# A change to a kernel

A Trainium2 kernel in raw Bass. Each change is traced through the code before it is run; then its result is given, and at the end why.

## The inputs

From the reference program:

~~~python
kernel_name = 'mk_adaln_ffn_d2_seqx_r8_4b042a'
~~~

The reference program's inputs, by name, type and shape:

~~~text
x: float32 [64, 32, 512]
itok_B_0_7: int32 [64]
itok_B_2182_4065: int32 [64]
itok_B_8_3872: int32 [64]
_lenS: int32 [64]
L0_cond_W_sess: float32 [8, 32, 64]
L0_cond_b_sess: float32 [8, 64]
L0_cond_W2: float32 [64, 32]
L0_cond_b2: float32 [32]
L0_ffn_W_base: float32 [512, 512]
L0_ffn_b_base: float32 [512]
L0_ffn_W_router: float32 [8, 512]
L0_ffn_A: float32 [8, 16, 512]
L0_ffn_B: float32 [8, 512, 16]
L1_cond_log_dt: float32 [32]
L1_cond_C: float32 [32, 64, 2]
L1_cond_log_A_real: float32 [32, 64]
L1_cond_A_imag: float32 [32, 64]
L1_cond_D: float32 [32]
L1_ffn_up: float32 [16, 32, 128]
L1_ffn_down: float32 [16, 128, 32]
L1_ffn_perm: int32 [512]
~~~

## The kernel

This version passes the check below. Parts that the changes do not touch are left out, as marked.

~~~python
from contextlib import ExitStack
import concourse.bass as bass
from concourse import mybir
P = 128
ALU = mybir.AluOpType
ACT = mybir.ActivationFunctionType
F32 = mybir.dt.float32
F16 = mybir.dt.float16
BF16 = mybir.dt.bfloat16
I32 = mybir.dt.int32
AX_X = mybir.AxisListType.X
ROUND = 1.5 * 2.0 ** 23
LOG2E = 1.4426950408889634
LN2_HI, LN2_LO = 0.693359375, -2.12194440e-4
EXP_COEFFS = [1 / 5040, 1 / 720, 1 / 120, 1 / 24, 1 / 6, 1 / 2, 1.0]
TWO_PI_PARTS = (6.28125, 1.9340515136718750e-3, 1.2556660176e-6)
HALF_PI = 1.5707963267948966
PI_BELOW = 3.1415925
BIG = 3.0e38
def adaln_ffn_kernel(nc, x, x_steps, sess_id, sess_chan_by4, seq_len, conv_len, w_sess, b_sess, w2, b2, w_base_t, b_base_c,
                     low_router_t, lora_b_t, log_dt, c_ri, log_a_re, a_im, d_skip, up, down, perm_c, perm_h, out):
    B, C, T = x.shape
    NS, _, HID = w_sess.shape
    NE = low_router_t.shape[1] - P
    RANK = P // NE
    NST = a_im.shape[1]
    NH, DH, M = up.shape
    KC = T // P
    NT = B * C // T
    TOK = T
    BPG = P // C
    NG = B // BPG
    GPT = NG // NT
    BPT = B // NT
    PAIRS = BPT // 2
    LR = P + NE
    CPQ = C // 4
    NA = 2
    CPA = C // NA
    TOKA = CPA * B
    HQ = NH // 4
    NQ = 4
    UNITS = NQ * HQ
    EARLY = 22
    AHEAD = 4
    NM = NG // 2
    WARM = 20
    KLEN = T + P
    NI, NJ = 16, 32
    NL = NJ + 2 * NI
    CH = C // 2
    k_rev = nc.dram_tensor("k_rev", [C, 2, KLEN], F16, kind="Internal")
    y_rows = [nc.dram_tensor(f"y_rows{q}", [T, CPQ * B], F32, kind="Internal") for q in range(NQ)]
    x1_rows = nc.dram_tensor("x1_rows", [NA, T, TOKA], F32, kind="Internal")
    out_rows = out.rearrange("a t g h b -> (a t) (g h b)")
    with ExitStack() as ctx:
        def sb(name, shape, dt=F32):
            return ctx.enter_context(nc.sbuf_tensor(name, shape, dt))
        def sem(name):
            return ctx.enter_context(nc.semaphore(name))
# ... lines 61 to 90 left out
        seq_col = sb("seq_col", [P, NG])
        t_row = sb("t_row", [P, T], F16)
        tmask = sb("tmask", [P, 4, T], F16)
# ... lines 94 to 96 left out
        wb_hi = wb[:, 0]
        wb_lo = wb[:, 1].bitcast(BF16)
# ... lines 99 to 125 left out
        wb_t = spare[:, 0:KC * T].rearrange("p (k t) -> p k t", k=KC)
# ... lines 127 to 137 left out
        ks = spare[:, 0:15 * (NST + 1)].rearrange("p (n s) -> p n s", n=15)
        kq = spare[:, 1024:1024 + 4 * NST].rearrange("p (a n) -> p a n", a=4)
        kai = spare[:, 1280:1280 + NST]
# ... lines 141 to 156 left out
        def toep(h, part):
            if h < C // 4:
                t = toep_0[:, h]
            elif h < C // 2:
                t = (ph, turns)[h // 4 - 2].rearrange("p h l -> p (h l)").bitcast(F16)
                t = t.rearrange("p (n two l) -> p n two l", two=2, l=T)[:, h % 4]
            else:
                t = x_sb[:, h - C // 2, :].bitcast(F16).rearrange("p (two l) -> p two l", two=2)
            return t if part is None else t[:, part, :] if part == 0 else t[:, part, :].bitcast(BF16)
        def y_tile(q):
            if q == 2:
                return wb[:, :, :, :].rearrange("p two k t -> p (two k t)").bitcast(F32).rearrange("p (k n) -> p k n", k=KC)
            t = (c0_hi, c0_lo)[q % 3][:, :, :, :].rearrange("p g k n -> p (g k n)").bitcast(F32)
            return t.rearrange("p (k n) -> p k n", k=KC)
        def heads_in(q, j):
            if q < 2:
                return toep_0[:, HQ * q + j].rearrange("p two l -> p (two l)").bitcast(F32)
            t = (ph, turns)[q - 2].rearrange("p h l -> p (h l)")
            return t[:, CPQ * B * j:CPQ * B * (j + 1)]
        def heads_part(u, part):
            t = tmask[:, 2 * (u % 2) + part, :]
            return t if part == 0 else t.bitcast(BF16)
        hid1 = hid0
        def ot(a, j):
            t = tables[:, :] if a else u[:, :, :, :, :].rearrange("p a k h b -> p (a k h b)")
            return t[:, TOKA * j:TOKA * (j + 1)]
        duo = [ctx.enter_context(nc.psum_tensor(f"duo{i}", [P, 2, 512], F32)) for i in range(4)]
        bank = [duo[i // 2][:, i % 2, :] for i in range(8)]
        def cond_banks(m):
            return bank[4:8] if m == 1 else bank[0:4]
        ps_y = bank[0:2]
        def ps_u(v):
            return duo[1 + v % 2] if v < 2 * HQ else duo[(v - 2 * HQ + 1) % 3]
# ... lines 190 to 193 left out
        s_b2 = sem("s_b2")
        s_ct = sem("s_ct")
        s_tu = sem("s_tu")
        s_k4p = sem("s_k4p")
        s_bs = sem("s_bs")
        s_w2 = sem("s_w2")
        s_x = [sem(f"s_x{i}") for i in range(NG)]
        s_wb = sem("s_wb")
        s_ar = sem("s_ar")
        s_bb = sem("s_bb")
        s_kin = sem("s_kin")
        s_kci = sem("s_kci")
        s_cm = sem("s_cm")
        s_wz = sem("s_wz")
        s_all = sem("s_all")
        s_tab = sem("s_tab")
        s_pick = sem("s_pick")
        s_pw = sem("s_pw")
        s_wa = sem("s_wa")
        s_l1 = sem("s_l1")
        s_skd = sem("s_skd")
# ... lines 215 to 217 left out
        s_row = sem("s_row")
        s_wg = [sem(f"s_wg{i}") for i in range(NG)]
        s_wm = sem("s_wm")
        s_ohe = sem("s_ohe")
# ... lines 222 to 239 left out
        s_ka = sem("s_ka")
        s_kra = sem("s_kra")
        s_kpo = sem("s_kpo")
        s_kb = sem("s_kb")
        s_ke = sem("s_ke")
        s_pch = sem("s_pch")
        s_kf = sem("s_kf")
        s_wbl = sem("s_wbl")
        s_k4 = sem("s_k4")
        s_tm = sem("s_tm")
        s_kt = sem("s_kt")
        s_khi = sem("s_khi")
        s_ks = sem("s_ks")
        s_kr = sem("s_kr")
        s_tp = [sem(f"s_tp{i}") for i in range(C // 4)]
        s_xt = [sem(f"s_xt{g}") for g in range(NT)]
        s_uf = sem("s_uf")
        s_cd = sem("s_cd")
        s_yf = sem("s_yf")
# ... lines 259 to 271 left out
        s_dch = sem("s_dch")
# ... lines 273 to 277 left out
        def ring(n):
            return bank[4 + unit[n] % 4]
        def linear_bank(g, i):
            return bank[i] if g == NT - 1 else ring(f"oc{g}{i}")
        def wait_filled(eng, n):
            eng.wait_ge(s_fd[unit[n] % 4], unit[n] // 4 + 1)
        def wait_freed(eng, n):
            eng.wait_ge(s_ff[unit[n] % 4], unit[n] // 4 + 1)
        def wait_free(eng, n):
            if unit[n] >= 4:
                eng.wait_ge(s_ff[unit[n] % 4], unit[n] // 4)
        def filled(ins, n):
            ins.then_inc(s_fd[unit[n] % 4], 1)
        def freed(ins, n):
            ins.then_inc(s_ff[unit[n] % 4], 1)
        def wait_linear(eng, g, i):
            if g == NT - 1:
                eng.wait_ge(s_l3d, i + 1)
            else:
                wait_filled(eng, f"oc{g}{i}")
        def wait_result(eng, g, i):
            if g == NT - 1:
                eng.wait_ge(s_l3f, i + 1)
            else:
                wait_freed(eng, f"oc{g}{i}")
        sess_row = sess_id.rearrange("(one b) -> one b", one=1)
        em1, ex, exm2 = ks[:, 6, 0:NST], ks[:, 7, 0:NST], ks[:, 3, 0:NST]
        sq, er = ks[:, 8, 0:NST], ks[:, 9, 0:NST]
        nr, ni, t1 = ks[:, 10, 0:NST], ks[:, 11, 0:NST], ks[:, 12, 0:NST]
        ar, ai, inv = ks[:, 13, 0:NST], kai[:, :], ks[:, 14, 0:NST]
        block = ctx.enter_context(nc.Block())
        @block.sync
        def _(sp):
            sp.dma_start(sc_all[:, :, :], bass.AP(tensor=sess_chan_by4.tensor, offset=0, ap=[[0, P], [2 * NG, BPG], [1, 2 * NG]])
                         ).then_inc(s_all, 16)
            xg = x.rearrange("(g b) c t -> g (b c) t", b=BPG)
            for i in range(2):
                sp.dma_start(x_sb[:, i, :], xg[i]).then_inc(s_x[i], 16)
            sp.dma_start(sc_w[:, :], bass.AP(tensor=sess_chan_by4.tensor, offset=0, ap=[[2 * NG, BPG], [0, C], [1, 2 * NG]])
                         ).then_inc(s_idx, 16)
            for i in range(2, GPT):
                sp.dma_start(x_sb[:, i, :], xg[i]).then_inc(s_x[i], 16)
            sp.dma_start(kai[:, :], bass.AP(tensor=a_im.tensor, offset=0, ap=[[0, 2], [NST, C], [1, NST]])).then_inc(s_kin, 16)
            sp.dma_start(seq_sb[:, :], seq_len.rearrange("(one b) -> one b", one=1).broadcast_to([P, B])).then_inc(s_seq, 16)
            sp.dma_start(kc[0:C, :, :], c_ri).then_inc(s_kci, 16)
            sp.dma_start(ar_t, low_router_t.rearrange("(k p) n -> p k n", p=P)).then_inc(s_ar, 16)
            for i in range(GPT, 2 * GPT):
                sp.dma_start(x_sb[:, i, :], xg[i]).then_inc(s_x[i], 16)
            sp.dma_start(wb_t, w_base_t.rearrange("(k p) o -> p k o", p=P)).then_inc(s_wb, 16)
            sp.dma_start(b_t, lora_b_t).then_inc(s_wb, 16)
            sp.dma_start(bb_col[:, :], b_base_c).then_inc(s_bb, 16)
            sp.dma_start(clen_sb[:, :], conv_len.rearrange("(one b) -> one b", one=1).broadcast_to([P, B])).then_inc(s_clen, 16)
            sp.dma_start(perm_sb[:, :], perm_c).then_inc(s_l1, 16)
            sp.dma_start(d_sb[:, :], d_skip.rearrange("(one h) -> one h", one=1)).then_inc(s_skd, 16)
            def load_steps(g):
                if g >= 2:
                    sp.wait_ge(s_res[g - 2], 32)
                    sp.wait_ge(s_ul, KC * (g - 1))
                sp.dma_start(u[:, g % 2].rearrange("p k h b -> p k (h b)"),
                             x_steps[g].rearrange("(k p) h b -> p k (h b)", p=P)).then_inc(s_xt[g], 16)
            def store_result(g):
                for i in range(KC):
                    wait_result(sp, g, i)
                for a in range(NA):
                    tok = slice(CPA * BPT * g, CPA * BPT * (g + 1))
                    sp.dma_start(x1_rows[a, :, tok].rearrange("(k p) n -> p k n", p=P),
                                 u[:, g % 2, :, CPA * a:CPA * (a + 1), :].rearrange("p k h b -> p k (h b)")).then_inc(s_res[g], 16)
# ... lines 345 to 362 left out
            def load_toeplitz(g):
                for h in range(CPQ * g, CPQ * (g + 1)):
                    src = bass.AP(tensor=k_rev, offset=2 * h * KLEN, ap=[[1, P], [KLEN, 2], [1, T]])
                    sp.dma_start(toep(h, None), src).then_inc(s_tp[h // 4], 16)
            def store_rows(q):
                for i in range(2):
                    sp.wait_ge(s_yf, CPQ // 2 * q + CPQ // 4 * (i + 1))
                    tok = slice(CPQ * B // 2 * i, CPQ * B // 2 * (i + 1))
                    sp.dma_start(y_rows[q][:, tok].rearrange("(k p) n -> p k n", p=P), y_tile(q)[:, :, tok]).then_inc(s_ys[q], 16)
            sp.wait_ge(s_wbl, 1)
            load_toeplitz(0)
            load_toeplitz(1)
            sp.wait_ge(s_hd, 2 * NG)
            store_result(2)
            load_toeplitz(2)
# ... lines 378 to 384 left out
        def _(pool):
# ... lines 386 to 390 left out
            nc.gpsimd.iota(ramp[:, :], [[-1, NE]], base=NE, channel_multiplier=0,
                           allow_small_or_imprecise_dtypes=True).then_inc(s_cst, 1)
            nc.gpsimd.memset(ident[:, :], 0.0).then_inc(s_idn, 1)
            pool.wait_ge(s_idn, 1)
            nc.gpsimd.affine_select(out=ident[:, :], in_=ident[:, :], compare_op=ALU.not_equal, fill=1.0, base=0,
                                    pattern=[[-1, P]], channel_multiplier=1).then_inc(s_idn, 1)
            nc.gpsimd.iota(t_row[:, :], [[1, T]], base=0, channel_multiplier=0, allow_small_or_imprecise_dtypes=True).then_inc(s_z0, 1)
            pool.wait_ge(s_row, 1)
            def session_weights(i):
                nc.gpsimd.indirect_dma_start(
                    out=w_raw[:, i, :], out_offset=None, in_=w_sess.rearrange("e c h -> (e c) h"),
                    in_offset=bass.IndirectOffsetOnAxis(ap=row_w[:, i:i + 1], axis=0)).then_inc(s_wg[i], 16)
            pool_chain = [0]
            def then(ins):
                pool_chain[0] += 1
                ins.then_inc(s_pch, 1)
                pool.wait_ge(s_pch, pool_chain[0])
            G = nc.gpsimd
            def kernel_phases():
                pool.wait_ge(s_kra, 1)
                turns_of, left, part_of = ks[:, 4, 0:NST], ks[:, 5, 0:NST], ks[:, 3, 0:NST]
                then(G.tensor_scalar(turns_of, kim, 1.0 / (4 * HALF_PI), ROUND, ALU.mult, ALU.add))
                then(G.tensor_scalar(turns_of, turns_of, ROUND, None, ALU.subtract))
                src = kim
                for part in TWO_PI_PARTS:
                    then(G.tensor_scalar(part_of, turns_of, part, None, ALU.mult))
                    then(G.tensor_tensor(left, src, part_of, ALU.subtract))
                    src = left
                G.tensor_scalar(left, left, -PI_BELOW, PI_BELOW, ALU.max, ALU.min).then_inc(s_ka, 1)
            def kernel_poles():
                then(G.tensor_scalar(ar, ke[:, 0:NST], -1.0, None, ALU.mult))
                then(G.tensor_tensor(inv, ar, ar, ALU.mult))
                then(G.tensor_tensor(t1, ai, ai, ALU.mult))
                then(G.tensor_tensor(inv, inv, t1, ALU.add))
                G.tensor_scalar(inv, inv, 0.5, None, ALU.mult).then_inc(s_kpo, 1)
            def kernel_gain():
                pool.wait_ge(s_kb, 1)
                pool.wait_ge(s_kci, 16)
                pool.wait_ge(s_ke, 1)
                lo = slice(0, C)
                zr, zi = kq[:, 0, :], kq[:, 1, :]
                ei = zi[lo]
                cr, ci = kc[lo, :, 0], kc[lo, :, 1]
                then(G.tensor_tensor(zi, ex, ksin[:, 0, :], ALU.mult))
                then(G.tensor_tensor(sq, ksin[:, 1, :], ksin[:, 1, :], ALU.mult))
                then(G.tensor_tensor(sq, sq, exm2, ALU.mult))
                G.tensor_tensor(zr, sq, ex, ALU.add)
                then(G.tensor_tensor(er[lo], sq[lo], em1[lo], ALU.add))
                then(G.tensor_tensor(nr[lo], cr, er[lo], ALU.mult))
                then(G.tensor_tensor(t1[lo], ci, ei, ALU.mult))
                then(G.tensor_tensor(nr[lo], nr[lo], t1[lo], ALU.subtract))
                then(G.tensor_tensor(ni[lo], cr, ei, ALU.mult))
                then(G.tensor_tensor(t1[lo], ci, er[lo], ALU.mult))
                then(G.tensor_tensor(ni[lo], ni[lo], t1[lo], ALU.add))
                then(G.tensor_tensor(t1[lo], nr[lo], ar[lo], ALU.mult))
                then(G.tensor_tensor(er[lo], ni[lo], ai[lo], ALU.mult))
                then(G.tensor_tensor(t1[lo], t1[lo], er[lo], ALU.add))
                then(G.tensor_tensor(sq[lo], nr[lo], ai[lo], ALU.mult))
                then(G.tensor_tensor(er[lo], ni[lo], ar[lo], ALU.mult))
                then(G.tensor_tensor(sq[lo], sq[lo], er[lo], ALU.subtract))
                G.tensor_tensor(kq[lo, 2, :], t1[lo], inv[lo], ALU.mult)
                G.tensor_tensor(kq[lo, 3, :], sq[lo], inv[lo], ALU.mult).then_inc(s_k4, 1)
            def result_lo(g, i):
                pool.wait_ge(s_uf, KC * g + i + 1)
                b = slice(BPT * g, BPT * (g + 1))
                nc.gpsimd.tensor_tensor(u_lo[:, i, :, b], u[:, g % 2, i], u_hi[:, i, :, b], ALU.subtract).then_inc(s_ul, 1)
            def later_mask(n):
                pool.wait_ge(s_ct, n - 3)
                nc.gpsimd.tensor_scalar(tmask[:, n % 4, :], t_row[:, :], seq_col[:, n:n + 1], None, ALU.is_lt).then_inc(s_tm, 1)
            for i in range(4, 8):
                session_weights(i)
            kernel_phases()
            kernel_poles()
            for n in range(4, 6):
                later_mask(n)
            for i in range(8, 10):
                session_weights(i)
            for n in range(6, 8):
                later_mask(n)
            for i in range(10, 12):
                session_weights(i)
            kernel_gain()
            for i in range(12, NG):
                session_weights(i)
            nc.gpsimd.memset(zeros[:, :, :], 0.0).then_inc(s_z0, 1)
            for g in range(NT):
                for i in range(KC - (g == NT - 1)):
                    result_lo(g, i)
                    if g < 2 and i == 2:
                        for n in range(4 * g + 8, 4 * g + 12):
                            later_mask(n)
            pool.wait_ge(s_yrow, 1)
            def gather(q):
                pool.wait_ge(s_ys[q], 32)
                for j in range(HQ):
                    nc.gpsimd.indirect_dma_start(
                        out=heads_in(q, j), out_offset=None, in_=y_rows[q][:, :],
                        in_offset=bass.IndirectOffsetOnAxis(ap=yrow_sb[:, j:j + 1], axis=0)).then_inc(s_yg[HQ * q + j], 16)
            def gather_x1(a):
                if a == 0:
                    pool.wait_ge(s_ul, NT * KC)
                    for g in range(NT):
                        pool.wait_ge(s_res[g], 32)
                for j in range(HQ):
                    nc.gpsimd.indirect_dma_start(
                        out=ot(a, j), out_offset=None, in_=x1_rows[:, :, :].rearrange("a t n -> (a t) n"),
                        in_offset=bass.IndirectOffsetOnAxis(ap=orow_sb[:, a, j:j + 1], axis=0)).then_inc(s_xr[HQ * a + j], 16)
            def put_rows(a):
                for j in range(HQ):
                    pool.wait_ge(s_oe, HQ * (2 * a + 1) + j + 1)
                    nc.gpsimd.indirect_dma_start(
                        out=out_rows, out_offset=bass.IndirectOffsetOnAxis(ap=orow_sb[:, a, j:j + 1], axis=0),
                        in_=ot(a, j), in_offset=None).then_inc(s_out, 16)
            gather(0)
            gather_x1(0)
# ... lines 506 to 509 left out
            for a in range(NA):
                put_rows(a)
            pool.wait_ge(s_out, 16 * NA * HQ)
        @block.scalar
        def _(act):
            act.dma_start(w_tab[:, :, :], w_sess.rearrange("(k e) c h -> (e c) k h", k=2)).then_inc(s_tab, 16)
            act.dma_start(sid_e[:, :], sess_row.broadcast_to([NS, B])).then_inc(s_bs, 16)
            act.dma_start(bs_sb[:, :], b_sess).then_inc(s_bs, 16)
            act.dma_start(kz[:, 0:NST], bass.AP(tensor=log_a_re.tensor, offset=0, ap=[[0, 2], [NST, C], [1, NST]])).then_inc(s_kin, 16)
            act.dma_start(kz[:, NST:NST + 1], bass.AP(tensor=log_dt.tensor, offset=0, ap=[[0, 2], [1, C], [1, 1]])).then_inc(s_kin, 16)
            act.dma_start(b2_col[:, :], bass.AP(tensor=b2.tensor, offset=0, ap=[[0, BPG], [1, C], [1, 1]])).then_inc(s_b2, 16)
            for i in range(2):
                act.dma_start(w2_sb[HID * i:HID * (i + 1), :], w2).then_inc(s_w2, 16)
            def gelu(m, r):
                act.wait_ge(s_hd, 4 * m + r + 1)
                if m >= 2 and r == 0:
                    act.wait_ge(s_hu, 2 * (m - 1))
                nc.scalar.activation(hid0[:, (4 * m + r) % 8, :], cond_banks(m)[r][:, :], ACT.Gelu,
                                     bias=bias_h[:, 4 * m + r:4 * m + r + 1]).then_inc(s_hg, 1)
            def cond_hi(n):
                g, i = n // GPT, n % GPT
                act.wait_ge(s_tu, n + 1)
                if g >= 2 and i == 0:
                    wait_filled(act, f"oc{g - 2}{KC - 1}")
                nc.scalar.copy(c0_hi[:, g % 2, :, P * i:P * (i + 1)],
                               cond_banks(n // 2)[2 + n % 2][:, :].rearrange("p (k n) -> p k n", k=KC)).then_inc(s_ch, 1)
            def spread(g):
                act.wait_ge(s_rd, g + 1)
                nc.scalar.activation(rs[:, 3, :], rs[:, 2, :], ACT.Tanh, scale=0.5).then_inc(s_rt, 1)
            def turned_hi(g):
                wait_filled(act, f"hw{g}")
                if g >= 1:
                    wait_linear(act, g - 1, KC - 1)
                nc.scalar.copy(hwt_hi[:, :], ring(f"hw{g}")[:, :]).then_inc(s_hwt, 1)
            def result_hi(g, i):
                wait_result(act, g, i)
                nc.scalar.copy(u_hi[:, i, :, BPT * g:BPT * (g + 1)], u[:, g % 2, i]).then_inc(s_uf, 1)
            def kernel_hi():
                act.wait_ge(s_kd, 2)
                for half in range(2):
                    nc.scalar.copy(k_half[:, CH * half:CH * (half + 1), 0, :],
                                   bank[half][0:NI, :].rearrange("p (h j) -> p h j", j=NJ)).then_inc(s_khi, 1)
            def kernel_turns():
                act.wait_ge(s_ka, 1)
                nc.scalar.activation(ex, kre, ACT.Tanh, scale=0.5)
                nc.scalar.activation(ksin[:, 0, :], ks[:, 5, 0:NST], ACT.Sin)
                nc.scalar.activation(ksin[:, 1, :], ks[:, 5, 0:NST], ACT.Sin, scale=0.5).then_inc(s_kb, 1)
            act.wait_ge(s_wz, 1)
            nc.scalar.activation(tiny[:, :], warm[0:1, 0:1], ACT.Gelu)
            act.wait_ge(s_b2, 16)
            act.wait_ge(s_bh, 1)
            for m in range(2):
                for r in range(4):
                    gelu(m, r)
            act.wait_ge(s_ar, 16)
            nc.scalar.copy(ar_hi[:, :, :], ar_t).then_inc(s_wh, 1)
            for n in range(2):
                cond_hi(n)
            act.wait_ge(s_wb, 32)
            nc.scalar.copy(wb_hi[:, :, :], wb_t).then_inc(s_wh, 1)
            for r in range(4):
                gelu(2, r)
            for n in range(2, 4):
                cond_hi(n)
            nc.scalar.copy(b_hi[:, :], b_t).then_inc(s_wh, 1)
            kernel_turns()
            for g in range(NT - 1):
                m = 2 * g + 2
                if g == 2:
                    for j in range(2):
                        cond_hi(2 * m + j)
                    spread(g)
                    kernel_hi()
                    turned_hi(g)
                    gelu(m + 1, 0)
                else:
                    spread(g)
# ... lines 587 to 604 left out
            act.wait_ge(s_l1, 48)
            act.wait_ge(s_tu, NG)
            nc.scalar.copy(up_hi, up_sb[:, :, :]).then_inc(s_uph, 1)
            for v in range(2 * UNITS):
# ... lines 609 to 613 left out
        def _(dve):
            V = nc.vector
            chain = [0]
            def link(ins):
                chain[0] += 1
                ins.then_inc(s_dch, 1)
                dve.wait_ge(s_dch, chain[0])
# ... lines 621 to 643 left out
            dve.wait_ge(s_idx, 16)
            V.tensor_scalar(row_w[:, :], sc_w[:, 0:NG], float(C), chan_of_p[:, 0:1], ALU.mult, ALU.add).then_inc(s_row, 1)
            V.tensor_scalar(quad_hot[:, :], quad_iota[:, :], quad_of_p[:, 0:1], None, ALU.is_equal)
            V.tensor_scalar(cmask[:, :], sc_w[:, NG:2 * NG], chan_of_p[:, 0:1], None, ALU.is_gt).then_inc(s_cm, 1)
            dve.wait_ge(s_bs, 32)
            V.tensor_scalar(onehot_e[:, :, :].rearrange("e j (m r) -> e j m r", r=BPG), sid_e[:, :].rearrange("e (m j r) -> e j m r", j=2, r=BPG), p_col[0:NS, 0:1], None,
                            ALU.is_equal).then_inc(s_ohe, 1)
            def picked_weights(i):
                dve.wait_ge(s_pw, i + 1)
                V.tensor_copy(w_raw[:, 2 * i:2 * i + 2, :], bank[5 + i][:, 2 * HID * i:2 * HID * (i + 1)].rearrange("p (n h) -> p n h", h=HID)
                              ).then_inc((s_wa, s_wm)[i], (1, 2)[i])
            def exp_range(dst_p, dst_scale, z, tmp_k, tmp_r):
                link(V.tensor_scalar(tmp_k, z, LOG2E, ROUND, ALU.mult, ALU.add))
                link(V.tensor_scalar(tmp_k, tmp_k, ROUND, -126.0, ALU.subtract, ALU.max))
                link(V.scalar_tensor_tensor(tmp_r, tmp_k, -LN2_HI, z, ALU.mult, ALU.add))
                link(V.scalar_tensor_tensor(tmp_r, tmp_k, -LN2_LO, tmp_r, ALU.mult, ALU.add))
                V.tensor_scalar(dst_scale, tmp_k, 127.0, 2.0 ** 23, ALU.add, ALU.mult)
                link(V.tensor_scalar(dst_p, tmp_r, EXP_COEFFS[0], None, ALU.mult))
            def exp_steps(dst_p, tmp_r, coeffs):
                for c in coeffs:
                    link(V.scalar_tensor_tensor(dst_p, dst_p, c, tmp_r, ALU.add, ALU.mult))
            N1 = NST + 1
            def kernel_rates():
                dve.wait_ge(s_kin, 48)
                exp_range(ks[:, 2, 0:N1], ksc[:, 0:N1], kz[:, :], ks[:, 0, 0:N1], ks[:, 1, 0:N1])
                exp_steps(ks[:, 2, 0:N1], ks[:, 1, 0:N1], EXP_COEFFS[1:4])
                picked_weights(1)
                exp_steps(ks[:, 2, 0:N1], ks[:, 1, 0:N1], EXP_COEFFS[4:])
                link(V.scalar_tensor_tensor(ke[:, :], ks[:, 2, 0:N1], 1.0, ksc[:, 0:N1].bitcast(F32), ALU.add, ALU.mult))
                dt = ke[:, NST:N1]
                for i, v in enumerate((1.0, float(NJ))):
                    V.memset(stride_re[C * i:C * (i + 1), :], -v)
                    ins = V.memset(stride_im[C * i:C * (i + 1), :], (1.0, -1.0)[i] * v)
                link(ins)
                V.tensor_scalar(kre, ke[:, 0:NST], dt, stride_re[:, 0:1], ALU.mult, ALU.mult)
                V.tensor_scalar(kim, kai[:, :], dt, stride_im[:, 0:1], ALU.mult, ALU.mult).then_inc(s_kra, 1)
            def kernel_decays():
                dve.wait_ge(s_kpo, 1)
                link(V.reciprocal(inv, inv))
                dve.wait_ge(s_kb, 1)
                link(V.tensor_scalar(exm2, ex, -1.0, 1.0, ALU.mult, ALU.add))
                link(V.reciprocal(exm2, exm2))
                link(V.scalar_tensor_tensor(em1, ex, 2.0, exm2, ALU.mult, ALU.mult))
                link(V.tensor_scalar(ex, em1, 1.0, None, ALU.add))
                V.tensor_scalar(exm2, ex, -2.0, None, ALU.mult).then_inc(s_ke, 1)
            def weights(n):
                dve.wait_ge(s_wg[n], 16)
                V.tensor_scalar(w_raw[:, n, :], w_raw[:, n, :], cmask[:, n:n + 1], None, ALU.mult).then_inc(s_wm, 1)
            def steps_mask(n):
                link(V.tensor_scalar(tmask[:, n % 4, :], t_row[:, :], seq_col[:, n:n + 1], None, ALU.is_lt))
            def cond_masked(n):
                dve.wait_ge(s_hu, n + 1)
                if n >= 2:
                    dve.wait_ge(s_tu, n - 1)
                if n >= 4:
                    dve.wait_ge(s_tm, n - 3)
                V.scalar_tensor_tensor(c_t[:, n % 2, :], cond_banks(n // 2)[n % 2][:, :], b2_col[:, 0:1], tmask[:, n % 4, :],
                                       ALU.add, ALU.mult).then_inc(s_ct, 1)
            def cond_lo(n):
                g, i = n // GPT, n % GPT
                dve.wait_ge(s_ch, n + 1)
                V.tensor_tensor(c0_lo[:, g % 2, :, P * i:P * (i + 1)],
                                cond_banks(n // 2)[2 + n % 2][:, :].rearrange("p (k n) -> p k n", k=KC),
                                c0_hi[:, g % 2, :, P * i:P * (i + 1)], ALU.subtract).then_inc(s_cl, 1)
            def turned_lo(g):
                dve.wait_ge(s_hwt, g + 1)
                ins = V.tensor_tensor(hwt_lo[:, :], ring(f"hw{g}")[:, :], hwt_hi[:, :], ALU.subtract)
                freed(ins, f"hw{g}")
            def low_rank(g, i):
                return ring(f"lr{g}{i}")
            def wide(a):
                return a.unsqueeze(2).broadcast_to([P, GPT, NE])
            ramps = ramp[:, :].unsqueeze(1).broadcast_to([P, GPT, NE])
            def top(logits, m, first, hot):
                link(V.tensor_reduce(rs[:, m, :], logits, AX_X, ALU.max))
                link(V.tensor_tensor(rt[:, 0], logits, wide(rs[:, m, :]), ALU.is_equal))
                link(V.tensor_tensor(rt[:, 0], rt[:, 0], ramps, ALU.mult))
                link(V.tensor_reduce(rs[:, first, :], rt[:, 0], AX_X, ALU.max))
                link(V.tensor_tensor(rt[:, hot], ramps, wide(rs[:, first, :]), ALU.is_equal))
            def route_first(g):
                for i in range(2):
                    wait_filled(dve, f"lr{g}{i}")
                    link(V.tensor_copy(lg[:, 2 * i:2 * i + 2, :],
                                       low_rank(g, i)[:, 0:2 * LR].rearrange("p (s n) -> p s n", n=LR)[:, :, P:LR]))
                top(lg[:, :, :], 0, 4, 1)
            def route_second(g):
                link(V.scalar_tensor_tensor(rt[:, 2], rt[:, 1], -BIG, lg[:, :, :], ALU.mult, ALU.add))
                link(V.tensor_reduce(rs[:, 1, :], rt[:, 2], AX_X, ALU.max))
                V.tensor_tensor(rs[:, 2, :], rs[:, 0, :], rs[:, 1, :], ALU.subtract).then_inc(s_rd, 1)
                link(V.tensor_tensor(rt[:, 0], rt[:, 2], wide(rs[:, 1, :]), ALU.is_equal))
                link(V.tensor_tensor(rt[:, 0], rt[:, 0], ramps, ALU.mult))
                link(V.tensor_reduce(rs[:, 5, :], rt[:, 0], AX_X, ALU.max))
                link(V.tensor_tensor(rt[:, 3], ramps, wide(rs[:, 5, :]), ALU.is_equal))
            def route_weights(g):
                dve.wait_ge(s_rt, g + 1)
                V.tensor_scalar(rs[:, 6, :], rs[:, 3, :], 1.0, None, ALU.add)
                link(V.tensor_scalar(rs[:, 7, :], rs[:, 3, :], -1.0, 1.0, ALU.mult, ALU.add))
                V.tensor_tensor(rt[:, 1], rt[:, 1], wide(rs[:, 6, :]), ALU.mult)
                link(V.tensor_tensor(rt[:, 3], rt[:, 3], wide(rs[:, 7, :]), ALU.mult))
                link(V.tensor_tensor(rt[:, 4], rt[:, 1], rt[:, 3], ALU.add))
                if g >= 1:
                    wait_filled(dve, f"hw{g - 1}")
                for i in range(2):
                    ins = V.tensor_tensor(
                        hw[:, 2 * i:2 * i + 2, :].rearrange("p s (e r) -> p s e r", e=NE),
                        low_rank(g, i)[:, 0:2 * LR].rearrange("p (s n) -> p s n", n=LR)[:, :, 0:P].rearrange("p s (e r) -> p s e r", e=NE),
                        rt[:, 4, 2 * i:2 * i + 2, :].unsqueeze(3).broadcast_to([P, 2, NE, RANK]), ALU.mult)
                    freed(ins, f"lr{g}{i}")
            def times(dst_re, dst_im, src, zre, zim, shape):
                n = 1
                for d in shape:
                    n *= d
                tmp = [prods[:, i, 0:2 * n].rearrange("p (c h l) -> p c h l", c=2, h=shape[0]) for i in range(2)]
                V.tensor_tensor(tmp[0], src, zre.unsqueeze(1).unsqueeze(3).broadcast_to([P, 2, *shape]), ALU.mult)
                link(V.tensor_tensor(tmp[1], src, zim.unsqueeze(1).unsqueeze(3).broadcast_to([P, 2, *shape]), ALU.mult))
                V.tensor_tensor(dst_re, tmp[0][:, 0], tmp[1][:, 1], ALU.subtract)
                return V.tensor_tensor(dst_im, tmp[0][:, 1], tmp[1][:, 0], ALU.add)
            def square(k):
                z = squares[:, k]
                link(times(squares[:, k + 1, 0, :].unsqueeze(2), squares[:, k + 1, 1, :].unsqueeze(2), z.unsqueeze(3),
                           z[:, 0, :], z[:, 1, :], (C, 1)))
            def doubled(k):
                m = 1 << k
                both = powers[:, :, 1:3].rearrange("p c g h l -> p c (g h) l")
                z = squares[:, k]
                link(times(both[:, 0, :, NI - 2 * m:NI - m], both[:, 1, :, NI - 2 * m:NI - m], both[:, :, :, NI - m:NI],
                           z[:, 0, :], z[:, 1, :], (C, m)))
            def kernel_bases():
                V.memset(powers[:, 0, 1, :, NI - 1], 1.0)
                V.memset(powers[:, 1, 1, :, NI - 1], 0.0)
                dve.wait_ge(s_k4p, 1)
                V.tensor_copy(squares[:, 0], bank[0][:, 0:2 * C].rearrange("p (c h) -> p c h", c=2))
                V.tensor_copy(powers[:, :, 2, :, NI - 1], bank[0][:, 2 * C:3 * C].rearrange("p (c h) -> p c h", c=2)).then_inc(s_kf, 1)
            def kernel_upper():
                dve.wait_ge(s_skd, 16)
                V.tensor_copy(skip_row[:, :, NJ - 1], d_sb[:, :])
                square(3)
                z = squares[:, 4]
                times(powers[:, 0, 0], powers[:, 1, 0], powers[:, :, 1], z[:, 0, 0:CH], z[:, 1, 0:CH], (CH, NI)).then_inc(s_kt, 1)
            def kernel_lo():
                for half in range(2):
                    dve.wait_ge(s_khi, half + 1)
                    V.tensor_tensor(k_half[:, CH * half:CH * (half + 1), 1, :].bitcast(BF16),
                                    bank[half][0:NI, :].rearrange("p (h j) -> p h j", j=NJ),
                                    k_half[:, CH * half:CH * (half + 1), 0, :], ALU.subtract).then_inc(s_ks, 1)
            def result(g, i):
                if i == 0:
                    dve.wait_ge(s_xt[g], 16)
                wait_linear(dve, g, i)
                v = u[:, g % 2, i]
                ins = V.scalar_tensor_tensor(v, linear_bank(g, i)[:, :].rearrange("p (b s) -> p s b", s=C), bb_col[:, i:i + 1], v,
                                             ALU.add, ALU.add)
                if g == NT - 1:
                    ins.then_inc(s_l3f, 1)
                else:
                    freed(ins, f"oc{g}{i}")
            def set_rows():
                dve.wait_ge(s_l1, 48)
                V.tensor_scalar(yrow_sb[:, :], perm_sb[:, :], P - 1, None, ALU.bitwise_xor)
                for a in range(NA):
                    last = V.tensor_scalar(orow_sb[:, a, :], perm_sb[:, :], float(T * a), None, ALU.add)
                last.then_inc(s_yrow, 1)
# ... lines 806 to 818 left out
            dve.wait_ge(s_wh, 1)
            V.tensor_tensor(ar_lo[:, :, :], ar_t, ar_hi[:, :, :], ALU.subtract).then_inc(s_wl, 1)
            for n in range(4, 6):
                weights(n)
            cond_lo(0)
            cond_lo(1)
            for n in range(2, 4):
                steps_mask(n)
            cond_masked(2)
            cond_masked(3)
            dve.wait_ge(s_wh, 2)
            V.tensor_tensor(wb_lo[:, :, :], wb_t, wb_hi[:, :, :], ALU.subtract).then_inc(s_wbl, 1)
            cond_lo(2)
            cond_lo(3)
            for n in range(6, 8):
                weights(n)
            dve.wait_ge(s_wh, 3)
            V.tensor_tensor(b_lo[:, :], b_t, b_hi[:, :], ALU.subtract).then_inc(s_wl, 1)
            dve.wait_ge(s_bb, 16)
            for g in range(NT - 1):
                m = 2 * g + 2
                route_first(g)
                for j in range(2):
                    cond_masked(2 * m + j)
                if g == 0:
                    kernel_decays()
                if g == 2:
                    kernel_upper()
                route_second(g)
                for j in range(2):
                    cond_lo(2 * m + j)
                route_weights(g)
                if g == 1:
                    doubled(1)
                    square(2)
                if g == 2:
                    kernel_lo()
                turned_lo(g)
                if g == 1:
                    doubled(2)
                result(g, 0)
                if g == 2:
                    result(g, 1)
                    result(g, 2)
                for j in range(2):
                    cond_masked(2 * (m + 1) + j)
                if g < 2:
                    result(g, 1)
                    result(g, 2)
                if g < NT - 2:
                    for n in range(2 * m + 4, 2 * m + 6):
                        weights(n)
                for j in range(2):
                    cond_lo(2 * (m + 1) + j)
                if g == 0:
                    kernel_bases()
                if g < NT - 2:
                    for n in range(2 * m + 6, 2 * m + 8):
                        weights(n)
                result(g, 3)
                if g == 0:
                    dve.wait_ge(s_kf, 1)
                    square(0)
                    doubled(0)
                    square(1)
                if g == 1:
                    doubled(3)
                    set_rows()
                if g == 2:
                    dve.wait_ge(s_clen, 16)
                    V.tensor_tensor(lmask[:, :, :], rstep_of[:, :].unsqueeze(2).broadcast_to([P, KC, B]),
                                    clen_sb[:, :].unsqueeze(1).broadcast_to([P, KC, B]), ALU.is_lt)
            route_first(NT - 1)
            route_second(NT - 1)
# ... lines 893 to 898 left out
            V.tensor_tensor(u_lo[:, KC - 1, :, last:B], u[:, (NT - 1) % 2, KC - 1], u_hi[:, KC - 1, :, last:B],
                            ALU.subtract).then_inc(s_ul, 1)
            def conv_out(n):
                q, j = n // (CPQ // 2), n % (CPQ // 2)
                if q == 3 and j == 0:
                    dve.wait_ge(s_ys[0], 32)
                dve.wait_ge(s_cd, 2 * (n + 1))
                v = y_tile(q)[:, :, 2 * B * j:2 * B * (j + 1)].rearrange("p k (c b) -> p c k b", c=2)
                V.tensor_tensor(v, ps_y[n % 2][:, :].rearrange("p (c k b) -> p c k b", c=2, k=KC),
                                lmask[:, :, :].unsqueeze(1).broadcast_to([P, 2, KC, B]), ALU.mult).then_inc(s_yf, 1)
            def heads_out(m):
                a, half, j = m // (2 * HQ), m // HQ % 2, m % HQ
                if half == 0:
                    dve.wait_ge(s_xr[HQ * a + j], 16)
                dve.wait_ge(s_od, m + 1)
                v = ot(a, j).rearrange("p (g h b) -> p h g b", g=NT, h=CPA)[:, CPQ * half:CPQ * (half + 1)]
                V.tensor_tensor(v, ps_o[m % 2][:, :].rearrange("p (h g b) -> p h g b", h=CPQ, g=NT), v, ALU.add).then_inc(s_oe, 1)
            def heads_split(u):
                dve.wait_ge(s_yg[u], 16)
                if u >= 2:
                    dve.wait_ge(s_ud, 4 * (u - 1))
                y = heads_in(u // HQ, u % HQ)
                link(V.tensor_copy(heads_part(u, 0), y))
                V.tensor_tensor(heads_part(u, 1), y, heads_part(u, 0), ALU.subtract).then_inc(s_sp, 1)
            dve.wait_ge(s_uph, 1)
            V.tensor_tensor(up_lo, up_sb[:, :, :], up_hi, ALU.subtract).then_inc(s_upl, 1)
            for n in range(EARLY // 2 - 1):
                conv_out(n)
# ... lines 927 to 944 left out
        def _(pe):
            mm = nc.tensor.matmul
            def first(m):
                for n in (2 * m, 2 * m + 1):
                    pe.wait_ge(s_x[n], 16)
                if m == 0:
                    pe.wait_ge(s_wa, 1)
                else:
                    pe.wait_ge(s_wm, 2 * m)
                if m == 1:
                    pe.wait_ge(s_bh, 1)
                if m == 2:
                    pe.wait_ge(s_cl, 2)
                if m >= 3:
                    pe.wait_ge(s_cl, 2 * m)
                if m == 4:
                    pe.wait_ge(s_kf, 1)
                if m == 7:
                    pe.wait_ge(s_ks, 2)
                for r in range(BPG):
                    rows = slice(C * r, C * (r + 1))
                    for j in range(2):
                        last = mm(cond_banks(m)[r][HID * j:HID * (j + 1), :], w_raw[rows, 2 * m + j, :], x_sb[rows, 2 * m + j, :],
                                  start=True, stop=True)
                    last.then_inc(s_hd, 1)
            def second(m):
                pe.wait_ge(s_hg, 4 * m + 4)
                if m == 0:
                    pe.wait_ge(s_w2, 32)
                for j in range(2):
                    rows = slice(HID * j, HID * (j + 1))
                    for r in range(BPG):
                        last = mm(cond_banks(m)[j][C * r:C * (r + 1), :], w2_sb[rows, :], hid0[rows, (4 * m + r) % 8, :],
                                  start=True, stop=True)
                    last.then_inc(s_hu, 1)
            def turned(m):
                for j in range(2):
                    pe.wait_ge(s_ct, 2 * m + j + 1)
                    for k in range(KC):
                        last = nc.tensor.transpose(cond_banks(m)[2 + j][:, P * k:P * (k + 1)], c_t[:, j, P * k:P * (k + 1)], ident[:, :])
                    last.then_inc(s_tu, 1)
            def low_rank(g, i):
                wait_free(pe, f"lr{g}{i}")
                if g == 0 and i == 0:
                    pe.wait_ge(s_ct, 3)
                    pe.wait_ge(s_wl, 1)
                acc = ring(f"lr{g}{i}")
                for s in range(2):
                    pe.wait_ge(s_cl, GPT * g + 2 * i + s + 1)
                    tok = slice(P * (2 * i + s), P * (2 * i + s + 1))
                    for k in range(KC):
                        for c, w in ((c0_hi, ar_hi), (c0_hi, ar_lo), (c0_lo, ar_hi)):
                            last = mm(acc[:, LR * s:LR * (s + 1)], c[:, g % 2, k, tok], w[:, k, :],
                                      start=(k == 0 and c is c0_hi and w is ar_hi), stop=(k == KC - 1 and c is c0_lo))
                filled(last, f"lr{g}{i}")
            def low_rank_turned(g):
                for i in range(2):
                    wait_freed(pe, f"lr{g}{i}")
                wait_free(pe, f"hw{g}")
                for s in range(GPT):
                    last = nc.tensor.transpose(ring(f"hw{g}")[:, P * s:P * (s + 1)], hw[:, s, :], ident[:, :])
                filled(last, f"hw{g}")
            def linear_base(g, i, ks):
                acc = linear_bank(g, i)
                if 0 in ks:
                    if g < NT - 1:
                        wait_free(pe, f"oc{g}{i}")
                    if g == 0 and i == 0:
                        pe.wait_ge(s_wbl, 1)
                for k in ks:
                    for w, c in ((wb_hi, c0_hi), (wb_hi, c0_lo), (wb_lo, c0_hi)):
                        mm(acc[:, :], w[:, k, P * i:P * (i + 1)], c[:, g % 2, k, :],
                           start=(k == 0 and w is wb_hi and c is c0_hi), stop=False, skip_group_check=True)
            def linear_lora(g, i):
                if i == 0:
                    wait_freed(pe, f"hw{g}")
                    pe.wait_ge(s_wl, 2)
                for w, h in ((b_hi, hwt_hi), (b_hi, hwt_lo), (b_lo, hwt_hi)):
                    last = mm(linear_bank(g, i)[:, :], w[:, P * i:P * (i + 1)], h[:, :], start=False, stop=(w is b_lo),
                              skip_group_check=True)
                if g == NT - 1:
                    last.then_inc(s_l3d, 1)
                else:
                    filled(last, f"oc{g}{i}")
# ... lines 1029 to 1056 left out
            def session_products(i):
                pe.wait_ge(s_pick, i + 1)
                if i == 0:
                    pe.wait_ge(s_tab, 16)
                for n in (2 * i, 2 * i + 1):
                    for k in range(2):
                        last = mm(bank[5 + i][:, HID * n:HID * (n + 1)], pick[:, n, k, :], w_tab[:, k, :], start=(k == 0), stop=(k == 1))
                last.then_inc(s_pw, 1)
# ... lines 1065 to 1068 left out
            last.then_inc(s_bm, 1)
            first(0)
            session_products(1)
            first(1)
            second(0)
            pe.wait_ge(s_idn, 2)
            turned(0)
            second(1)
            first(2)
            low_rank(0, 0)
            turned(1)
            for g in range(NT - 1):
                m = 2 * g + 2
                if g >= 1:
                    low_rank(g, 0)
                    first(m)
                low_rank(g, 1)
                linear_base(g, 0, (0,))
                second(m)
                linear_base(g, 0, (1, 2, 3))
                turned(m)
                linear_base(g, 1, range(KC))
                if g < 2:
# ... lines 1092 to 1125 left out
            def conv_acc(h):
                return ps_y[(h // 2) % 2][:, KC * B * (h % 2):KC * B * (h % 2 + 1)]
            def conv_ahead(h):
                pe.wait_ge(s_tp[h // 4], 64)
                for part in range(2):
                    for d in range(1, KC):
                        block_d = slice(P * (KC - 1 - d), P * (KC - d))
                        mm(conv_acc(h)[:, B * d:KC * B], toep(h, part)[:, block_d], u_hi[:, 0:KC - d, h, :],
                           start=(h % 2 == 0 and d == 1 and part == 0), stop=False, skip_group_check=True)
# ... lines 1135 to 1179 left out
            def falls(u):
                pe.wait_ge(s_ug, 2 * (u + 1))
                if u >= 2:
                    pe.wait_ge(s_oe, u - 1)
                for i in range(4):
                    last = mm(ps_o[u % 2][DH * i:DH * (i + 1), :], down_sb[:, 4 * (u % HQ) + i, :], hid1[:, (4 * u + i) % 8, :],
                              start=True, stop=True)
                last.then_inc(s_od, 1)
# ... lines 1188 to 1208 left out
def kernel(**inputs):
# ... lines 1210 to 1242 left out
    for name, a in laid_out.items():
        a = _np.ascontiguousarray(a)
        arrays[f"in_{name}"] = a
        args.append(nc.dram_tensor(f"in_{name}", a.shape, _mybir.dt.from_np(a.dtype), kind="ExternalInput").ap())
    batches, channels, steps = v["x"].shape
    res = nc.dram_tensor("out_dram", (2, steps, 4, channels // 2, batches // 4), _mybir.dt.float32, kind="ExternalOutput").ap()
# ... lines 1249 to 1252 left out
~~~

## The check

Each version is built for the chip and then run in the instruction-level simulator with its race detector on. The run must end, and the outputs must be finite and agree with the reference within bounds. A version can fail by a data race, a semaphore race, a deadlock, NaN or inf, wrong values, a read of memory that it has not written, or a refusal by the build. The simulator fills memory that was never written with NaN and refuses most reads of bytes that still belong to an earlier tile. The race detector takes semaphore waits and drains, with what follows from them, as order. Queue order serves between TensorE's matmuls and transposes, except in the row-tile case below; on another engine it does not order a compute instruction's write after an earlier compute instruction's read, whatever the distance. It also counts as data races, when nothing orders them, two engines on one PSUM bank and 32-partition quadrant, reads included; two matmuls from different row tiles of one tiling mode into one bank and quadrant; and two Pool instructions in which different Q7 cores both read or both write the same 16 partitions, the cores being counted from each operand's start partition. A wait on an engine's compute instruction covers its earlier compute instructions. Most reads of SBUF or PSUM bytes last written under another tensor's name are refused, padding included.

## Change 1, to the kernel above

~~~diff
--- before.py
+++ after.py
@@ -202,6 +202,7 @@
         s_ar = sem("s_ar")
         s_bb = sem("s_bb")
         s_kin = sem("s_kin")
+        s_kai = sem("s_kai")
         s_kci = sem("s_kci")
         s_cm = sem("s_cm")
         s_wz = sem("s_wz")
@@ -246,7 +247,6 @@
         s_kf = sem("s_kf")
         s_wbl = sem("s_wbl")
         s_k4 = sem("s_k4")
-        s_tm = sem("s_tm")
         s_kt = sem("s_kt")
         s_khi = sem("s_khi")
         s_ks = sem("s_ks")
@@ -317,7 +317,7 @@
                          ).then_inc(s_idx, 16)
             for i in range(2, GPT):
                 sp.dma_start(x_sb[:, i, :], xg[i]).then_inc(s_x[i], 16)
-            sp.dma_start(kai[:, :], bass.AP(tensor=a_im.tensor, offset=0, ap=[[0, 2], [NST, C], [1, NST]])).then_inc(s_kin, 16)
+            sp.dma_start(kai[:, :], bass.AP(tensor=a_im.tensor, offset=0, ap=[[0, 2], [NST, C], [1, NST]])).then_inc(s_kai, 16)
             sp.dma_start(seq_sb[:, :], seq_len.rearrange("(one b) -> one b", one=1).broadcast_to([P, B])).then_inc(s_seq, 16)
             sp.dma_start(kc[0:C, :, :], c_ri).then_inc(s_kci, 16)
             sp.dma_start(ar_t, low_router_t.rearrange("(k p) n -> p k n", p=P)).then_inc(s_ar, 16)
@@ -454,31 +454,19 @@
                 pool.wait_ge(s_uf, KC * g + i + 1)
                 b = slice(BPT * g, BPT * (g + 1))
                 nc.gpsimd.tensor_tensor(u_lo[:, i, :, b], u[:, g % 2, i], u_hi[:, i, :, b], ALU.subtract).then_inc(s_ul, 1)
-            def later_mask(n):
-                pool.wait_ge(s_ct, n - 3)
-                nc.gpsimd.tensor_scalar(tmask[:, n % 4, :], t_row[:, :], seq_col[:, n:n + 1], None, ALU.is_lt).then_inc(s_tm, 1)
             for i in range(4, 8):
                 session_weights(i)
             kernel_phases()
             kernel_poles()
-            for n in range(4, 6):
-                later_mask(n)
-            for i in range(8, 10):
-                session_weights(i)
-            for n in range(6, 8):
-                later_mask(n)
-            for i in range(10, 12):
+            for i in range(8, 14):
                 session_weights(i)
             kernel_gain()
-            for i in range(12, NG):
+            for i in range(14, NG):
                 session_weights(i)
             nc.gpsimd.memset(zeros[:, :, :], 0.0).then_inc(s_z0, 1)
             for g in range(NT):
                 for i in range(KC - (g == NT - 1)):
                     result_lo(g, i)
-                    if g < 2 and i == 2:
-                        for n in range(4 * g + 8, 4 * g + 12):
-                            later_mask(n)
             pool.wait_ge(s_yrow, 1)
             def gather(q):
                 pool.wait_ge(s_ys[q], 32)
@@ -567,10 +555,11 @@
                 cond_hi(n)
             act.wait_ge(s_wb, 32)
             nc.scalar.copy(wb_hi[:, :, :], wb_t).then_inc(s_wh, 1)
-            for r in range(4):
+            for r in range(3):
                 gelu(2, r)
             for n in range(2, 4):
                 cond_hi(n)
+            gelu(2, 3)
             nc.scalar.copy(b_hi[:, :], b_t).then_inc(s_wh, 1)
             kernel_turns()
             for g in range(NT - 1):
@@ -664,7 +653,7 @@
                     link(V.scalar_tensor_tensor(dst_p, dst_p, c, tmp_r, ALU.add, ALU.mult))
             N1 = NST + 1
             def kernel_rates():
-                dve.wait_ge(s_kin, 48)
+                dve.wait_ge(s_kin, 32)
                 exp_range(ks[:, 2, 0:N1], ksc[:, 0:N1], kz[:, :], ks[:, 0, 0:N1], ks[:, 1, 0:N1])
                 exp_steps(ks[:, 2, 0:N1], ks[:, 1, 0:N1], EXP_COEFFS[1:4])
                 picked_weights(1)
@@ -676,6 +665,7 @@
                     ins = V.memset(stride_im[C * i:C * (i + 1), :], (1.0, -1.0)[i] * v)
                 link(ins)
                 V.tensor_scalar(kre, ke[:, 0:NST], dt, stride_re[:, 0:1], ALU.mult, ALU.mult)
+                dve.wait_ge(s_kai, 16)
                 V.tensor_scalar(kim, kai[:, :], dt, stride_im[:, 0:1], ALU.mult, ALU.mult).then_inc(s_kra, 1)
             def kernel_decays():
                 dve.wait_ge(s_kpo, 1)
@@ -690,13 +680,13 @@
                 dve.wait_ge(s_wg[n], 16)
                 V.tensor_scalar(w_raw[:, n, :], w_raw[:, n, :], cmask[:, n:n + 1], None, ALU.mult).then_inc(s_wm, 1)
             def steps_mask(n):
+                if n >= 4:
+                    dve.wait_ge(s_ct, n - 3)
                 link(V.tensor_scalar(tmask[:, n % 4, :], t_row[:, :], seq_col[:, n:n + 1], None, ALU.is_lt))
             def cond_masked(n):
                 dve.wait_ge(s_hu, n + 1)
                 if n >= 2:
                     dve.wait_ge(s_tu, n - 1)
-                if n >= 4:
-                    dve.wait_ge(s_tm, n - 3)
                 V.scalar_tensor_tensor(c_t[:, n % 2, :], cond_banks(n // 2)[n % 2][:, :], b2_col[:, 0:1], tmask[:, n % 4, :],
                                        ALU.add, ALU.mult).then_inc(s_ct, 1)
             def cond_lo(n):
@@ -827,13 +817,16 @@
             cond_masked(2)
             cond_masked(3)
             dve.wait_ge(s_wh, 2)
-            V.tensor_tensor(wb_lo[:, :, :], wb_t, wb_hi[:, :, :], ALU.subtract).then_inc(s_wbl, 1)
+            V.tensor_tensor(wb_lo[:, 0:2, :], wb_t[:, 0:2], wb_hi[:, 0:2, :], ALU.subtract).then_inc(s_wbl, 1)
             cond_lo(2)
             cond_lo(3)
+            V.tensor_tensor(wb_lo[:, 2:4, :], wb_t[:, 2:4], wb_hi[:, 2:4, :], ALU.subtract).then_inc(s_wbl, 1)
             for n in range(6, 8):
                 weights(n)
             dve.wait_ge(s_wh, 3)
             V.tensor_tensor(b_lo[:, :], b_t, b_hi[:, :], ALU.subtract).then_inc(s_wl, 1)
+            for n in range(4, 6):
+                steps_mask(n)
             dve.wait_ge(s_bb, 16)
             for g in range(NT - 1):
                 m = 2 * g + 2
@@ -848,6 +841,12 @@
                 for j in range(2):
                     cond_lo(2 * m + j)
                 route_weights(g)
+                if g == 0:
+                    for n in range(6, 8):
+                        steps_mask(n)
+                if g < 2:
+                    for n in range(2 * m + 4, 2 * m + 6):
+                        steps_mask(n)
                 if g == 1:
                     doubled(1)
                     square(2)
@@ -856,6 +855,9 @@
                 turned_lo(g)
                 if g == 1:
                     doubled(2)
+                if g < 2:
+                    for n in range(2 * m + 4, 2 * m + 8 - 2 * g):
+                        weights(n)
                 result(g, 0)
                 if g == 2:
                     result(g, 1)
@@ -866,14 +868,14 @@
                     result(g, 1)
                     result(g, 2)
                 if g < NT - 2:
-                    for n in range(2 * m + 4, 2 * m + 6):
-                        weights(n)
+                    for n in range(2 * m + 6, 2 * m + 8):
+                        steps_mask(n)
                 for j in range(2):
                     cond_lo(2 * (m + 1) + j)
                 if g == 0:
                     kernel_bases()
-                if g < NT - 2:
-                    for n in range(2 * m + 6, 2 * m + 8):
+                if g == 1:
+                    for n in range(14, NG):
                         weights(n)
                 result(g, 3)
                 if g == 0:
@@ -1011,6 +1013,8 @@
                         wait_free(pe, f"oc{g}{i}")
                     if g == 0 and i == 0:
                         pe.wait_ge(s_wbl, 1)
+                if 1 in ks and g == 0 and i == 0:
+                    pe.wait_ge(s_wbl, 2)
                 for k in ks:
                     for w, c in ((wb_hi, c0_hi), (wb_hi, c0_lo), (wb_lo, c0_hi)):
                         mm(acc[:, :], w[:, k, P * i:P * (i + 1)], c[:, g % 2, k, :],
@@ -1075,8 +1079,8 @@
             turned(0)
             second(1)
             first(2)
+            turned(1)
             low_rank(0, 0)
-            turned(1)
             for g in range(NT - 1):
                 m = 2 * g + 2
                 if g >= 1:
~~~

### Trace

1. The diff, hunk by hunk.
- New semaphore `s_kai`; `s_tm` deleted; the `kai` DMA moves from `s_kin` to `s_kai`.
- Pool loses `later_mask` (writes of `tmask`, waits on `s_ct`); gathers regroup to 8..13 before `kernel_gain`, 14..15 after.
- ACT: `gelu(2, 3)` goes behind `cond_hi(2)`, `cond_hi(3)`.
- DVE `kernel_rates`: `s_kin` 48 becomes 32, with `s_kai` 16 before `kim`.
- DVE `steps_mask` gains a wait on `s_ct`; `cond_masked` drops `s_tm`; masks 4..15 move to DVE.
- `wb_lo` is split in two halves, `s_wbl` reaching 2; `linear_base` gains a wait for 2.
- DVE `weights` 8..15 move earlier.
- PE: `turned(1)` precedes `low_rank(0, 0)`.

2. Sizes. `C`=32 and `BPG`=4 fit the four `cond_banks`; `first` reaches m=7, so `NG`=16, `B`=64, `T`=512, `KC`=4, `NT`=4, `GPT`=4.

3. `s_kin`. The remaining printed increments are the two `kz` DMAs on the ACT queue, 16 each: total 32. The wait of 32 needs both in full, which is what the Trainium skill's DMA page demands of a completion count. Who orders `kai` before its readers? `dve.wait_ge(s_kai, 16)` stands before the `kim` instruction. Pool reads `ai` in `kernel_poles`, after `pool.wait_ge(s_kra, 1)`, and `s_kra` is on the `kim` instruction behind that wait. `kre` is issued earlier on DVE, so `s_kra` covers it.

4. Masks, order of values. Is each mask written before its reader and after the old reader of its slot `n % 4`?
- Masks 4, 5 follow `cond_masked(3)`; waits are `s_ct` 1 and 2. Slots 0, 1 were read by 0 and 1. Met.
- g=0, m=2: `cond_masked(4)`, `(5)`, then masks 6, 7 (waits 3, 4) and 8, 9 (range(8, 10), waits 5, 6). `s_ct` reaches 6 by then. Next `cond_masked(6)`, `(7)`, then masks 10, 11 (range(10, 12), waits 7, 8). Met.
- g=1, m=4: `cond_masked(8)`, `(9)`; masks 12, 13 wait 9, 10; `cond_masked(10)`, `(11)`; masks 14, 15 wait 11, 12. Met.
- g=2: no mask added; `cond_masked` 12..15 read slots 0..3.
Every wait asks only for an earlier DVE instruction, so there is no self-deadlock. The write after read is closed by `dve.wait_ge(s_ct, n - 3)`, the read after write by `link`, which waits on `s_dch`. Operands are those of masks 2 and 3, which DVE writes already from `t_row` and `seq_col`.

5. Did Pool's removed `s_ct` waits order anything else? The `zeros` memset used to follow `s_ct` >= 4. It now follows `kernel_gain`, which waits `s_ke`; `kernel_decays` runs after `cond_masked(5)`, so six `s_ct` increments are implied. `result_lo(0, 3)` used to follow `s_ct` 8; `s_uf` 4 depends on `result(0, 3)`, issued after `cond_masked(7)`. `result_lo(1, 3)` likewise follows `cond_masked(11)`. The order survives. Pool neighbours all start at partition 0, so core shares agree.

6. Gathers and `weights`. The `s_wm` sequence: `picked_weights(1)` gives 2; 4..7 give 6; at g=0 range(8, 12) gives 10; at g=1 range(12, 14) gives 12, then 14, 15 give 14. `first(7)` wants 14 and `first(m)` finds columns 2m, 2m+1 in order. Can DVE stall on Pool at g=0? Gathers 8..13 follow `kernel_poles`, whose result `kernel_decays` already awaited through `s_kpo`. Gathers 14, 15 follow `kernel_gain`, which needs `s_kb`, `s_kci` and `s_ke`; the last came at g=0, before `weights(14)` at g=1. No cycle. Each gather has its own column and its own `s_wg`.

7. ACT order. `second(2)` waits `s_hg` 12, which is `gelu(2, 3)`, now behind `cond_hi(3)` with `s_tu` 4. PE issues `turned(1)` right after `first(2)`, so `s_tu` 4 does not depend on `second(2)`. `turned(1)` needs `s_ct` 4: `cond_masked(3)`, needing `s_hu` 4 from `second(1)` and `s_tu` 2. DVE first does `cond_lo(0)`, `(1)`, fed by `cond_hi(0)`, `(1)`. All earlier. `gelu(2, 3)` reads bank 3, which PE overwrites only after the `s_hg` 12 wait. The `hid0` slots 0..3 keep the `s_hu` 2 wait at r=0. `b_hi` and `s_wh` 3 come after `gelu(2, 3)`, whose need is `s_hd` 12 from `first(2)`. Closed.

8. PE swap. `turned(1)` writes banks 6 and 7. `low_rank(0, 0)` uses a ring bank among 4..7; the `unit` table is not printed, so its number is not certain. If it begins the ring it is bank 4, last read by `cond_masked(2)`, covered by `pe.wait_ge(s_ct, 3)`. Would a bank of 6 or 7 be spoiled? It would already have been spoiled by `turned(1)` following it under the old order, so 4 or 5 is implied; for 5, `s_ct` 4 has been waited in `turned(1)`. The next units come after `low_rank(0, 1)`'s waits for `s_cl` 3 and 4, when `cond_lo(2)` and `(3)` have left banks 6 and 7.

9. The `wb_lo` halves. `linear_base(0, 0, (0,))` waits `s_wbl` 1 and reads only `wb_lo[:, 0]`. The `(1, 2, 3)` call meets `1 in ks` and waits 2 before k=1. Later blocks follow on PE. DVE reaches the second half after `cond_lo(3)`, which needs `s_ch` 4, available per step 7; `second(2)` in between needs no DVE value after it. No cycle.

10. The suspicious place: `sp.wait_ge(s_wbl, 1)` before `load_toeplitz(0)` is unchanged. It used to cover the whole read of `wb_t`, now only blocks 0 and 1. Could a Toeplitz DMA overwrite `wb_t[:, 2:4]`, if they share bytes? The loads read `k_rev`, whose content comes from `k_half`; `kernel_lo` writes that at g=2 with `s_ks`, long after the second `wb_lo` instruction on DVE. The store to `k_rev` must await `s_ks`, and the load must await that store; these waits are in left-out lines. A wait on `s_ks` covers all earlier DVE instructions, so the second half has finished reading. The weak wait is redundant here.

11. Does the `spare` aliasing of `wb_t` and `ks` matter? `kai` and `wb_t` are both loaded by SP with no wait between, so one name must be rebound in left-out lines. On DVE itself, the next `link` in `steps_mask(4)` covers the second-half read before later DVE writes.

12. Weighing. No fault is established. The riskiest access is the second-half read of `wb_t` against the Toeplitz loads, closed by the data chain through `kernel_lo`'s `.then_inc(s_ks, 1)`; the recycled mask slots are closed by `dve.wait_ge(s_ct, n - 3)`. The remaining doubt lies in left-out waits. The forecast is a pass.

Verdict before the run: it passes the check (chance of passing: 84 in 100).

### Result

The version passed the check. It also gave the right result on a Trainium2 chip.

## Why change 1 passed

A near version failed with a data race:

~~~text
RaceCondition: Single-core race (core 0)
WRITE(tmask) without proper synchronization with prior op READ(tmask) which is DVE instruction #107, but this WRITE is only synchronized with DVE instructions through #101.
Prior Instruction I-921 : DVE TensorScalarPtr wait:S[s_tu]>=5 out=[dt.float32@c_t_set:[[1024, 128], [1, 512]]] in=[dt.float32@duo0_set:[[1024, 128], [1, 512]], dt.float32@b2_col_set:[[1, 128], [1, 1]], dt.float16@tmask_set+1024:[[2048, 128], [1, 512]]] op0=AluOpType.add reverse0=False op1=AluOpType.mult reverse1=False apply_transpose=False is_tensor_scalar_addr=False is_scalar_tensor_tensor=True is_tensor_tensor_scan=False negate_second_output=False  update:S[s_ct]++1
[cut]
~~~

From that version to this one:

~~~diff
--- before.py
+++ after.py
@@ -681,4 +681,6 @@
                 V.tensor_scalar(w_raw[:, n, :], w_raw[:, n, :], cmask[:, n:n + 1], None, ALU.mult).then_inc(s_wm, 1)
             def steps_mask(n):
+                if n >= 4:
+                    dve.wait_ge(s_ct, n - 3)
                 link(V.tensor_scalar(tmask[:, n % 4, :], t_row[:, :], seq_col[:, n:n + 1], None, ALU.is_lt))
             def cond_masked(n):
~~~

The change moves masks 4 to 15 from Pool to DVE, so `steps_mask(n)` rewrites slot `n % 4` of `tmask` on the engine whose `cond_masked(n - 4)` reads it. The check states that queue order on DVE does not order a write after an earlier read, whatever the distance. That rule, from the check and the message, decides the case. `dve.wait_ge(s_ct, n - 3)` keeps it right: `cond_masked(n - 4)` makes increment number n - 3.

The near version lacks that wait. Its prior instruction waits `S[s_tu]>=5`, hence n = 6, and reads `tmask_set+1024`, slot 2 of 512-element slots. The message, as far as it is shown, prints no writer; the next write of slot 2 is likely `steps_mask(10)`, which now waits for `s_ct` 7.

Between them stand `cond_masked(7)`, `result(0, 1)` and `result(0, 2)`, with no `link`. The `result` waits reach back through `linear_lora` to `turned_lo(0)`. After that come four `weights`, `result(0, 0)` and `cond_masked(6)`: six instructions, matching #101 against #107 (likely). Masks 4 to 9 have a `link` between the old reader and the new write, so an earlier slot need not have been flagged.

The chip result covers the version with the wait. No chip run of the near version is shown. The Trainium skill measures stale reads after DVE writes, not this write after a read.

The trace in hindsight. One line of step 1 is false: it has `weights` 8..15 move earlier, but 14 and 15 keep their place before `result(1, 3)`, and only 8..13 move. Nothing later rests on it, and step 6 places them rightly. Step 4 decided it: it paired each recycled slot with the `s_ct` value of its old reader, and its waits 1 to 12 recount correctly. Step 12 puts the `wb_t` read first as riskiest, but the near run shows the mask slots needed their own wait. Step 8 inferred the ring bank because `unit` is not printed; steps 10 and 11 rest on left-out waits and a presumed rebinding of `spare`. The pass settles that the checker found no race there, though not by which lines.

To carry over. When a buffer's writer moves onto the DVE queue that also reads it, pair each slot rewrite with its last reader and check for a semaphore wait covering that reader; a chained wait on an earlier instruction does not cover it.
